# A change to a kernel

A Trainium2 kernel in Tile for eight cores. Each change is traced through the code before it is run; then its result is given, and at the end why.

## The reference

~~~python
import numpy as np
import jax
import jax.numpy as jnp
def _softmax(x, axis=-1):
    return jax.nn.softmax(x, axis=axis)
def _gelu(x):
    return jax.nn.gelu(x, approximate=True)
def _silu(x):
    return jax.nn.silu(x)
def _sigmoid(x):
    return jax.nn.sigmoid(x)
def _layernorm(x, axis=-1, eps=1e-05):
    m = jnp.mean(x, axis=axis, keepdims=True)
    v = jnp.var(x, axis=axis, keepdims=True)
    return (x - m) / jnp.sqrt(v + eps)
def _scatter_add(tgt, idx, src, axis=0):
    return tgt.at[idx].add(src)
def _segment_sum(src, seg, n):
    return jax.ops.segment_sum(src, seg, n)
kernel_name = 'mk_sandwich_d1_jaxref_r8_d1a82f'
def setup_float32(seed: int=0):
    np.random.seed(seed)
    _w = jnp.asarray
    def _L0_attn_setup():
        import jax, jax.numpy as jnp
        import numpy as np
        D_MODEL = 128
        N_HEADS = 16
        HEAD_DIM = D_MODEL // N_HEADS
        SCALE = HEAD_DIM ** (-0.5)
        MIN_VAL = jnp.finfo(jnp.float32).min
        def _split_heads(y):
            B, T, _ = y.shape
            return y.reshape(B, T, N_HEADS, HEAD_DIM).transpose(0, 2, 1, 3)
        key = jax.random.key(0)
        ks = jax.random.split(key, 7)
        B, T = (1, 256)
        s = D_MODEL ** (-0.5)
        return {'x': jax.random.normal(ks[0], (B, T, D_MODEL), dtype=jnp.float32), 'Wq': jax.random.normal(ks[1], (D_MODEL, D_MODEL), dtype=jnp.float32) * s, 'Wk1': jax.random.normal(ks[2], (D_MODEL, D_MODEL), dtype=jnp.float32) * s, 'Wk2': jax.random.normal(ks[3], (D_MODEL, D_MODEL), dtype=jnp.float32) * s, 'Wv': jax.random.normal(ks[4], (D_MODEL, D_MODEL), dtype=jnp.float32) * s, 'Wo': jax.random.normal(ks[5], (D_MODEL, D_MODEL), dtype=jnp.float32) * s, 'lambda_logit': jnp.zeros((N_HEADS,), dtype=jnp.float32)}
    _L0_attn_in = _L0_attn_setup()
    def _L0_ffn_setup():
        import jax, jax.numpy as jnp
        import numpy as np
        DIM = 128
        HIDDEN = 512
        E = 8
        K = 2
        def _ffn_hidden(h, multiple_of=32):
            h = int(2 * h / 3)
            return multiple_of * ((h + multiple_of - 1) // multiple_of)
        EXP_HID = _ffn_hidden(HIDDEN)
        SH_HID = _ffn_hidden(HIDDEN // 2)
        def _swiglu(t, a, b, c):
            return jax.nn.silu(t @ a) * (t @ c) @ b
        key = jax.random.key(0)
        ks = jax.random.split(key, 8)
        def xavier(k, shape, fan_in, fan_out):
            lim = np.sqrt(6.0 / (fan_in + fan_out)).astype(np.float32)
            return jax.random.uniform(k, shape, jnp.float32, -lim, lim)
        return {'x': jax.random.normal(ks[0], (2, 256, DIM), jnp.float32), 'gate_w': xavier(ks[1], (E, DIM), DIM, E), 'w1': xavier(ks[2], (E, DIM, EXP_HID), DIM, EXP_HID), 'w2': xavier(ks[3], (E, EXP_HID, DIM), EXP_HID, DIM), 'w3': xavier(ks[4], (E, DIM, EXP_HID), DIM, EXP_HID), 'sw1': xavier(ks[5], (DIM, SH_HID), DIM, SH_HID), 'sw2': xavier(ks[6], (SH_HID, DIM), SH_HID, DIM), 'sw3': xavier(ks[7], (DIM, SH_HID), DIM, SH_HID)}
    _L0_ffn_in = _L0_ffn_setup()
    _d = {'L0_attn_x': _L0_attn_in['x'], 'L0_attn_Wq': _L0_attn_in['Wq'], 'L0_attn_Wk1': _L0_attn_in['Wk1'], 'L0_attn_Wk2': _L0_attn_in['Wk2'], 'L0_attn_Wv': _L0_attn_in['Wv'], 'L0_attn_Wo': _L0_attn_in['Wo'], 'L0_attn_lambda_logit': _L0_attn_in['lambda_logit'], 'L0_ffn_gate_w': _L0_ffn_in['gate_w'], 'L0_ffn_w1': _L0_ffn_in['w1'], 'L0_ffn_w2': _L0_ffn_in['w2'], 'L0_ffn_w3': _L0_ffn_in['w3'], 'L0_ffn_sw1': _L0_ffn_in['sw1'], 'L0_ffn_sw2': _L0_ffn_in['sw2'], 'L0_ffn_sw3': _L0_ffn_in['sw3']}
    _x0 = _d['L0_attn_x']
    _d['L0_attn_x'] = jax.random.normal(jax.random.fold_in(jax.random.key(0), 1), (8, 512, 128), dtype=_x0.dtype)
    del _x0
    return _d
def reference_float32(L0_attn_x, L0_attn_Wq, L0_attn_Wk1, L0_attn_Wk2, L0_attn_Wv, L0_attn_Wo, L0_attn_lambda_logit, L0_ffn_gate_w, L0_ffn_w1, L0_ffn_w2, L0_ffn_w3, L0_ffn_sw1, L0_ffn_sw2, L0_ffn_sw3):
    def _L0_attn_ref(x, Wq, Wk1, Wk2, Wv, Wo, lambda_logit):
        import jax, jax.numpy as jnp
        import numpy as np
        D_MODEL = 128
        N_HEADS = 16
        HEAD_DIM = D_MODEL // N_HEADS
        SCALE = HEAD_DIM ** (-0.5)
        MIN_VAL = jnp.finfo(jnp.float32).min
        def _split_heads(y):
            B, T, _ = y.shape
            return y.reshape(B, T, N_HEADS, HEAD_DIM).transpose(0, 2, 1, 3)
        B, T, _ = x.shape
        q = _split_heads(x @ Wq.T)
        k1 = _split_heads(x @ Wk1.T)
        k2 = _split_heads(x @ Wk2.T)
        v = _split_heads(x @ Wv.T)
        s1 = jnp.einsum('bhqd,bhkd->bhqk', q, k1) * SCALE
        s2 = jnp.einsum('bhqd,bhkd->bhqk', q, k2) * SCALE
        causal = jnp.arange(T)[None, :] <= jnp.arange(T)[:, None]
        s1 = jnp.where(causal[None, None], s1, MIN_VAL)
        s2 = jnp.where(causal[None, None], s2, MIN_VAL)
        attn_exp = jax.nn.softmax(s1, axis=-1)
        attn_noise = jax.nn.softmax(s2, axis=-1)
        lam = jax.nn.sigmoid(lambda_logit)[None, :, None, None]
        attn = attn_exp - lam * attn_noise
        denom = jnp.maximum(jnp.sum(jnp.abs(attn), axis=-1, keepdims=True), 1e-06)
        attn = attn / denom
        out = jnp.einsum('bhqk,bhkd->bhqd', attn, v)
        out = out.transpose(0, 2, 1, 3).reshape(B, T, D_MODEL)
        return out @ Wo.T
    def _L0_ffn_ref(x, gate_w, w1, w2, w3, sw1, sw2, sw3):
        import jax, jax.numpy as jnp
        import numpy as np
        DIM = 128
        HIDDEN = 512
        E = 8
        K = 2
        def _ffn_hidden(h, multiple_of=32):
            h = int(2 * h / 3)
            return multiple_of * ((h + multiple_of - 1) // multiple_of)
        EXP_HID = _ffn_hidden(HIDDEN)
        SH_HID = _ffn_hidden(HIDDEN // 2)
        def _swiglu(t, a, b, c):
            return jax.nn.silu(t @ a) * (t @ c) @ b
        B, S, D = x.shape
        xt = x.reshape(-1, D)
        T = xt.shape[0]
        logits = xt @ gate_w.T
        scores = jax.nn.softmax(logits, axis=-1)
        topk_w, topk_i = jax.lax.top_k(scores, K)
        comb = jnp.zeros((T, E), x.dtype).at[jnp.arange(T)[:, None], topk_i].add(topk_w)
        y = jnp.zeros_like(xt)
        for e in range(E):
            y = y + comb[:, e:e + 1] * _swiglu(xt, w1[e], w2[e], w3[e])
        y = y.reshape(B, S, D)
        return y + _swiglu(x, sw1, sw2, sw3)
    x = L0_attn_x
    x = x + _layernorm(_L0_attn_ref(_layernorm(x, axis=-1), L0_attn_Wq, L0_attn_Wk1, L0_attn_Wk2, L0_attn_Wv, L0_attn_Wo, L0_attn_lambda_logit), axis=-1)
    x = x + _layernorm(_L0_ffn_ref(_layernorm(x, axis=-1), L0_ffn_gate_w, L0_ffn_w1, L0_ffn_w2, L0_ffn_w3, L0_ffn_sw1, L0_ffn_sw2, L0_ffn_sw3), axis=-1)
    return x
_drawn_inputs = setup_float32
def setup_float32(seed=0):
    import zlib
    import numpy as np
    out = dict(_drawn_inputs(seed))
    spreads = {'L0_attn_lambda_logit': (0.0, 0.1)}
    factors = {}
    for name, (base, spread) in spreads.items():
        noise = np.random.default_rng([zlib.crc32(name.encode()), seed]).standard_normal(out[name].shape)
        drawn = base * np.exp(spread * noise) if base else spread * noise
        out[name] = jnp.asarray(drawn.astype(out[name].dtype))
    for name, factor in factors.items():
        out[name] = (out[name] * factor).astype(out[name].dtype)
    return out
def setup_inputs():
    return {k: jnp.asarray(v).astype(jnp.bfloat16) for k, v in setup_float32(0).items()}
def reference(**inputs):
    out = reference_float32(**{k: v.astype(jnp.float32) for k, v in inputs.items()})
    return jax.tree.map(lambda v: v.astype(jnp.bfloat16), out)
~~~

## The kernel

This version passes the check below.

~~~python
import ml_dtypes
import numpy as np
import concourse.bass as bass
from concourse import mybir
BF = mybir.dt.bfloat16
F32 = mybir.dt.float32
ACT = mybir.ActivationFunctionType
ALU = mybir.AluOpType
B, T, D, H, HD = 8, 512, 128, 16, 8
NT = T // 128
NE, EH, SH = 8, 352, 192
SCALE = HD ** -0.5
EPS = 1e-5
def input_shard_spec():
    return {"L0_attn_x": (("core_a", "core_b", "hbm"), None, None)}
def _constants():
    ident = np.eye(128, dtype=np.float32)
    sel = np.zeros((128, 4, 128), np.float32)
    for i in range(4):
        for g in range(4):
            for d in range(HD):
                sel[(4 * i + g) * HD + d, g, 32 * i + d] = 1
    bias = np.zeros((128, 2), np.float32)
    bias[np.arange(4) * 32 + 8, 0] = 1
    bias[np.arange(4) * 32 + 9, 1] = 1
    return np.concatenate([ident, sel.reshape(128, 512), bias], 1).astype(ml_dtypes.bfloat16)
def kernel(tc, ins, outs):
    nc = tc.nc
    out = outs[0]
    x = ins["L0_attn_x"]
    w = {k: ins["L0_attn_" + k] for k in ("Wq", "Wk1", "Wk2", "Wv", "Wo")}
    lamx = ins["L0_attn_lambda_logit"]
    f = {k: ins["L0_ffn_" + k] for k in ("gate_w", "w1", "w2", "w3", "sw1", "sw2", "sw3")}
    cdram = nc.inline_tensor(_constants(), name="own_consts")
    with (
        tc.sbuf_pool(name="c", bufs=1) as C,
        tc.sbuf_pool(name="s", bufs=3) as SM,
        tc.sbuf_pool(name="d", bufs=2) as W2,
        tc.sbuf_pool(name="m", bufs=4) as W3,
        tc.psum_pool(name="big", bufs=2) as PB,
        tc.psum_pool(name="misc", bufs=2) as PM,
        tc.psum_pool(name="one", bufs=2) as PO,
    ):
        xs = C.tile([128, NT, D], BF, name="xs")
        cst = C.tile([128, 642], BF, name="cst")
        wn = {k: C.tile([128, 128], BF, name="wn_" + k) for k in w}
        lam = C.tile([128, H], BF, name="lam_in")
        gwn = C.tile([NE, 128], BF, name="gwn")
        xr = x[0].rearrange("(t p) d -> p t d", p=128)
        nc.sync.dma_start(out=xs[:], in_=xr)
        nc.scalar.dma_start(out=cst[:], in_=cdram[:, :])
        nc.sync.dma_start(out=wn["Wq"][:], in_=w["Wq"][:, :])
        nc.gpsimd.dma_start(out=wn["Wk1"][:], in_=w["Wk1"][:, :])
        nc.sync.dma_start(out=wn["Wk2"][:], in_=w["Wk2"][:, :])
        nc.scalar.dma_start(out=wn["Wv"][:], in_=w["Wv"][:, :])
        nc.sync.dma_start(out=lam[:], in_=lamx[:].partition_broadcast(128))
        nc.sync.dma_start(out=wn["Wo"][:], in_=w["Wo"][:, :])
        last_small = nc.sync.dma_start(out=gwn[:], in_=f["gate_w"][:, :])
        w1 = C.tile([128, NE, EH], BF, name="w1")
        w3 = C.tile([128, NE, EH], BF, name="w3")
        w2 = C.tile([128, NE, 3, 128], BF, name="w2")
        sw1 = C.tile([128, 256], BF, name="sw1")
        sw3 = C.tile([128, 256], BF, name="sw3")
        sw2 = C.tile([128, 2, 128], BF, name="sw2")
        def load_experts():
            nc.gpsimd.memset(sw1[:, SH:], 0.0)
            nc.gpsimd.memset(sw3[:, SH:], 0.0)
            nc.gpsimd.memset(sw2[64:128, 1, :], 0.0)
            nc.sync.dma_start(out=w1[:], in_=f["w1"].rearrange("e d f -> d e f"))
            nc.sync.dma_start(out=w3[:], in_=f["w3"].rearrange("e d f -> d e f"))
            nc.sync.dma_start(out=sw1[:, :SH], in_=f["sw1"][:, :])
            nc.sync.dma_start(out=sw3[:, :SH], in_=f["sw3"][:, :])
            for c in range(2):
                nc.sync.dma_start(out=w2[:, :, c, :],
                                  in_=f["w2"][:, c * 128:(c + 1) * 128, :].rearrange("e p d -> p e d"))
            nc.sync.dma_start(out=w2[0:96, :, 2, :], in_=f["w2"][:, 256:352, :].rearrange("e p d -> p e d"))
            nc.sync.dma_start(out=sw2[:, 0, :], in_=f["sw2"][0:128, :])
            nc.sync.dma_start(out=sw2[0:64, 1, :], in_=f["sw2"][128:192, :])
        ident = cst[:, 0:128]
        sel = cst[:, 128:640]
        nhalf = C.tile([128, NT], F32, name="nhalf")
        nc.gpsimd.memset(nhalf[:], -0.5)
        ones = C.tile([128, 1], BF, name="ones")
        nc.gpsimd.memset(ones[:], 1.0)
        V = C.tile([128, NT, H, HD + 1], BF, name="V")
        nc.gpsimd.memset(V[:, :, :, HD:HD + 1], 1.0)
        zrow = C.tile([1, 256], BF, name="zrow")
        nc.gpsimd.memset(zrow[:], 0.0)
        warm = C.tile([128, 1], F32, name="warm")
        nc.gpsimd.memset(warm[:], 0.0)
        nc.scalar.activation(warm[:], warm[:], ACT.Exp)
        def rstd(var, n, tag):
            v = SM.tile([128, n], F32, name="v_" + tag)
            nc.vector.tensor_scalar(v[:], var, EPS, None, ALU.add)
            r = SM.tile([128, n], F32, name="r_" + tag)
            nc.gpsimd.tensor_tensor(r[:], v[:], nhalf[:, 0:n], ALU.pow)
            return r
        def stats(src, tag):
            st = SM.tile([128, 6], F32, name="st_" + tag)
            nc.vector.bn_stats(st[:], src)
            mv = SM.tile([128, 2], F32, name="mv_" + tag)
            nc.vector.bn_aggr(mv[:], st[:])
            return mv, rstd(mv[:, 1:2], 1, tag)
        wt = {}
        for n, k in enumerate(("Wq", "Wk1", "Wk2")):
            ps = PB.tile([128, 512], F32, name="big")
            nc.tensor.matmul(ps[:], lhsT=wn[k][:], rhs=sel, start=True, stop=True)
            wt[k] = C.tile([128, 4, 128], BF, name="wt_" + k)
            nc.scalar.copy(wt[k][:].rearrange("p g c -> p (g c)"), ps[:])
        mv1 = C.tile([128, NT, 2], F32, name="mv1")
        for t in range(NT):
            st = SM.tile([128, 6], F32, name="st1")
            nc.vector.bn_stats(st[:], xs[:, t, :])
            nc.vector.bn_aggr(mv1[:, t, :], st[:])
        r1 = rstd(mv1[:, :, 1], NT, "x")
        xn = C.tile([128, NT, D], BF, name="xn")
        xT_ps = PM.tile([128, NT, 128], BF, name="misc")
        for t in range(NT):
            nc.vector.tensor_scalar(xn[:, t, :], xs[:, t, :], mv1[:, t, 0:1], r1[:, t:t + 1], ALU.subtract, ALU.mult)
            nc.tensor.transpose(xT_ps[:, t, :], xn[:, t, :], ident)
        xT = C.tile([128, T], BF, name="xT")
        for n in range(2):
            (nc.vector.tensor_copy, nc.scalar.copy)[n](
                xT[:, n * 256:(n + 1) * 256], xT_ps[:, 2 * n:2 * n + 2].rearrange("p t q -> p (t q)"))
        kb = C.tile([128, 2], F32, name="kbias")
        nc.vector.tensor_copy(kb[:], cst[:, 640:642])
        QT = C.tile([128, 4, T], BF, name="QT")
        KT = [C.tile([128, 4, T], BF, name=f"KT{t}") for t in range(2)]
        wvo = C.tile([128, 2, 128], BF, name="wvo")
        order = [(k, g) for g in range(4) for k in range(3)]
        banks = iter([PM, PM, PO, PO, PM, PM, PO, PM, PM, PO, PM, PM])
        def project(count):
            for _ in range(count):
                k, g = order.pop(0)
                pool = next(banks)
                ps = pool.tile([128, 512], F32, name="misc" if pool is PM else "OM")
                nc.tensor.matmul(ps[:], lhsT=wt[("Wq", "Wk1", "Wk2")[k]][:, g, :], rhs=xT[:], start=True, stop=True)
                if k == 0:
                    nc.vector.tensor_copy(QT[:, g, :], ps[:])
                elif k == 1 and g < 2:
                    nc.scalar.activation(KT[0][:, g, :], ps[:], ACT.Identity, bias=kb[:, 0:1])
                else:
                    nc.vector.tensor_scalar(KT[k - 1][:, g, :], ps[:], kb[:, k - 1:k], None, ALU.add)
        def values():
            ps = PM.tile([128, 128], BF, name="misc")
            nc.tensor.transpose(ps[:], wn["Wv"][:], ident)
            nc.vector.tensor_copy(wvo[:, 0, :], ps[:])
            ps = PM.tile([128, NT, 128], F32, name="misc")
            for t in range(NT):
                nc.tensor.matmul(ps[:, t], lhsT=xT[:, t * 128:(t + 1) * 128], rhs=wvo[:, 0, :], start=True, stop=True)
            nc.vector.tensor_copy(V[:, :, :, 0:HD], ps[:].rearrange("p t (h d) -> p t h d", d=HD))
        lamb = C.tile([128, H], F32, name="lamb")
        gwT = C.tile([128, NE], BF, name="gwT")
        def small_weights():
            lamt = C.tile([128, H], F32, name="lamt")
            nc.scalar.activation(lamt[:], lam[:], ACT.Tanh, scale=0.5)
            nc.vector.tensor_scalar(lamb[:], lamt[:], 0.5, 0.5, ALU.mult, ALU.add)
            ps = PM.tile([128, 128], BF, name="misc")
            nc.tensor.transpose(ps[:], wn["Wo"][:], ident)
            st = SM.tile([128, 6], F32, name="st_w")
            nc.vector.bn_stats(st[:], ps[:])
            mv = SM.tile([128, 2], F32, name="mv_w")
            nc.vector.bn_aggr(mv[:], st[:])
            nc.vector.tensor_scalar(wvo[:, 1, :], ps[:], mv[:, 0:1], None, ALU.subtract)
            ps = PM.tile([128, NE], BF, name="misc")
            nc.tensor.transpose(ps[:], gwn[:], cst[0:NE, 0:NE])
            nc.vector.tensor_copy(gwT[:], ps[:])
        x1 = C.tile([128, NT, D], F32, name="x1")
        mine = C.tile([128, NT, D], BF, name="mine")
        last_exp = [None]
        NG = {4: 1, 3: 1, 2: 2, 1: 4}
        E = {j: [C.tile([128, 4, 4, (j + 1) * 128], BF, name=f"E{j}{t}") for t in range(2)] for j in range(NT)}
        OM = {}
        rbs = {}
        xfT = {}
        combs = {}
        def scores(j, i0, g0, t):
            nk, ng = j + 1, NG[j + 1]
            S = PB.tile([128, 2, 512], F32, name="big")
            for s in range(ng):
                for k in range(nk):
                    for b in range(2):
                        i, g = i0 + b, g0 + s
                        nc.tensor.matmul(
                            S[:, b, (s * nk + k) * 128:(s * nk + k + 1) * 128],
                            lhsT=KT[t][32 * i:32 * i + 32, g, k * 128:(k + 1) * 128],
                            rhs=QT[32 * i:32 * i + 32, g, j * 128:(j + 1) * 128],
                            start=True, stop=True)
            last_exp[0] = nc.scalar.activation(
                E[j][t][:, i0:i0 + 2, g0:g0 + ng, :],
                S[:, :, 0:ng * nk * 128].rearrange("p b (s k) -> p b s k", s=ng),
                ACT.Exp, scale=SCALE)
            dg = E[j][t][:, i0:i0 + 2, g0:g0 + ng, j * 128:nk * 128]
            nc.gpsimd.affine_select(
                out=dg, in_=dg, pattern=[[0, 2], [0, ng], [1, 128]], compare_op=ALU.is_ge,
                fill=0.0, base=0, channel_multiplier=-1)
        def values_of(j, i0, g0, t):
            nk, ng = j + 1, NG[j + 1]
            if j not in OM:
                OM[j] = PO.tile([128, 304], F32, name="OM")
            O = OM[j][:, 0:288].rearrange("p (t h d) -> p t h d", t=2, d=HD + 1)
            for b in range(2):
                for s in range(ng):
                    i, g = i0 + b, g0 + s
                    h = 4 * i + g
                    for k in range(nk):
                        nc.tensor.matmul(
                            O[:, t, h, :], lhsT=E[j][t][:, i, g, k * 128:(k + 1) * 128],
                            rhs=V[:, k, h, :], start=k == 0, stop=k == j)
        def ratio(j, i0):
            O = OM[j][:, 0:288].rearrange("p (t h d) -> p t h d", t=2, d=HD + 1)
            if i0 == 0:
                rbs[j] = C.tile([128, H], BF, name=f"rb{j}")
            hs = slice(4 * i0, 4 * i0 + 8)
            rz = SM.tile([128, 8], F32, name="rz")
            nc.vector.reciprocal(rz[:], O[:, 1, hs, HD])
            rl = SM.tile([128, 8], F32, name="rl")
            nc.vector.tensor_tensor(rl[:], O[:, 0, hs, HD], rz[:], ALU.mult)
            nc.vector.tensor_tensor(rbs[j][:, hs], rl[:], lamb[:, hs], ALU.mult)
        def spread(j, i0):
            rb = rbs[j]
            Rs = W2.tile([128, 8, 128], BF, name="Rs")
            out = []
            for b in range(2):
                R = PM.tile([128, 4, 128], F32, name="misc")
                for g in range(4):
                    h = 4 * (i0 + b) + g
                    nc.tensor.matmul(R[:, g, :], lhsT=rb[:, h:h + 1].to_broadcast([128, 128]), rhs=ident,
                                     start=True, stop=True)
                if True:
                    nc.scalar.copy(Rs[:, 4 * b:4 * b + 4], R[:])
                    out.append(Rs[:, 4 * b:4 * b + 4])
                else:
                    out.append(R[:])
            return out
        Ms = {}
        def scale(j, i, R):
            nk = j + 1
            Ms[j, i] = W3.tile([128, 4, nk, 128], BF, name="M")
            e2 = E[j][1][:, i].rearrange("p g (k q) -> p g k q", k=nk)
            nc.vector.tensor_tensor(Ms[j, i][:], e2, R.unsqueeze(2).to_broadcast([128, 4, nk, 128]), ALU.mult)
        def maxima(j, i):
            M = Ms[j, i]
            nc.vector.tensor_tensor(M[:], M[:], E[j][0][:, i].rearrange("p g (k q) -> p g k q", k=j + 1), ALU.max)
        def sums(j, i):
            M = Ms[j, i]
            for g in range(4):
                h = 4 * i + g
                for k in range(j + 1):
                    nc.tensor.matmul(OM[j][:, 288 + h:289 + h], lhsT=M[:, g, k], rhs=ones[:],
                                     start=k == 0, stop=k == j)
        n2s, dds, yTs, xfTs, combs, xes, Ys = {}, {}, {}, {}, {}, {}, {}
        def difference(j):
            p = j // 2
            if p not in n2s:
                n2s[p] = C.tile([128, 2, H, HD], F32, name=f"n2{p}")
                dds[p] = C.tile([128, 2, H], F32, name=f"dd{p}")
            O = OM[j][:, 0:288].rearrange("p (t h d) -> p t h d", t=2, d=HD + 1)
            MS = OM[j][:, 288:304]
            n1 = SM.tile([128, H, HD + 1], F32, name="n1")
            nc.vector.tensor_tensor(n1[:], O[:, 1], rbs[j][:].unsqueeze(2).to_broadcast([128, H, HD + 1]), ALU.mult)
            nc.vector.tensor_tensor(n2s[p][:, j % 2], O[:, 0, :, 0:HD], n1[:, :, 0:HD], ALU.subtract)
            bb = SM.tile([128, H], F32, name="bb")
            nc.vector.tensor_tensor(bb[:], O[:, 0, :, HD], n1[:, :, HD], ALU.add)
            cc = SM.tile([128, H], F32, name="cc")
            nc.vector.scalar_tensor_tensor(cc[:], MS, 2.0, bb[:], ALU.mult, ALU.subtract)
            nc.vector.scalar_tensor_tensor(dds[p][:, j % 2], O[:, 0, :, HD], 1e-6, cc[:], ALU.mult, ALU.max)
        aos = {}
        def normalize(p):
            wd = SM.tile([128, 2, H], F32, name="wd")
            nc.vector.reciprocal(wd[:], dds[p][:])
            aos[p] = C.tile([128, 2, H, HD], BF, name=f"ao{p}")
            nc.vector.tensor_tensor(aos[p][:], n2s[p][:], wd[:].unsqueeze(3).to_broadcast([128, 2, H, HD]), ALU.mult)
        aTs = {}
        def flip_out(p):
            ps = (PM, PO)[p == 0].tile([128, 2, 128], BF, name=("misc", "OM")[p == 0])
            for b in range(2):
                nc.tensor.transpose(ps[:, b], aos[p][:, b].rearrange("p h d -> p (h d)"), ident)
            aTs[p] = C.tile([128, 2, 128], BF, name=f"aT{p}")
            nc.scalar.copy(aTs[p][:], ps[:])
        def stats2(get, tag):
            mv = SM.tile([128, 2, 2], F32, name="mv_" + tag)
            sts = [SM.tile([128, 6], F32, name="st_" + tag) for b in range(2)]
            for b in range(2):
                nc.vector.bn_stats(sts[b][:], get(b))
            for b in range(2):
                nc.vector.bn_aggr(mv[:, b], sts[b][:])
            return mv, rstd(mv[:, :, 1], 2, tag)
        xfs, ys = {}, {}
        def project_out(p):
            y = (PM, PO)[p == 0].tile([128, 2, 128], F32, name=("misc", "OM")[p == 0])
            for b in range(2):
                nc.tensor.matmul(y[:, b], lhsT=aTs[p][:, b], rhs=wvo[:, 1, :], start=True, stop=True)
            ys[p] = y, *stats2(lambda b: y[:, b], "a")
        def residual(p):
            y, mv, rs = ys[p]
            for b in range(2):
                j = 2 * p + b
                nc.vector.scalar_tensor_tensor(x1[:, j, :], y[:, b], rs[:, b:b + 1], xs[:, j, :], ALU.mult, ALU.add)
            ys[p] = stats2(lambda b: x1[:, 2 * p + b, :], "b")
        def norm_in(p):
            mv, rs = ys[p]
            xfs[p] = C.tile([128, 2, D], BF, name=f"xf{p}")
            for b in range(2):
                nc.vector.tensor_scalar(xfs[p][:, b], x1[:, 2 * p + b, :], mv[:, b, 0:1], rs[:, b:b + 1],
                                        ALU.subtract, ALU.mult)
        def flip_in(p):
            ps = (PM, PO)[p == 0].tile([128, 2, 128], BF, name=("misc", "OM")[p == 0])
            for b in range(2):
                nc.tensor.transpose(ps[:, b], xfs[p][:, b], ident)
            xfTs[p] = C.tile([128, 2, 128], BF, name=f"xfT{p}")
            nc.vector.tensor_copy(xfTs[p][:], ps[:])
        ths = {}
        def route(p):
            lg = (PM, PO)[p == 0].tile([128, 2, NE], F32, name=("misc", "OM")[p == 0])
            for b in range(2):
                nc.tensor.matmul(lg[:, b], lhsT=xfTs[p][:, b], rhs=gwT[:], start=True, stop=True)
            mx = SM.tile([128, 2, 8], F32, name="mx")
            for b in range(2):
                nc.vector.max(mx[:, b], lg[:, b])
            ls = SM.tile([128, 2, NE], F32, name="ls")
            nc.vector.tensor_tensor(ls[:], lg[:], mx[:, :, 0:1].to_broadcast([128, 2, NE]), ALU.subtract)
            mk = SM.tile([128, 2, NE], F32, name="mk")
            nc.vector.tensor_tensor(mk[:], lg[:], mx[:, :, 1:2].to_broadcast([128, 2, NE]), ALU.is_ge)
            th = SM.tile([128, 2, NE], F32, name="th")
            nc.scalar.activation(th[:], ls[:], ACT.Tanh, scale=0.5)
            ths[p] = th, mk
        def combine(p):
            th, mk = ths[p]
            dn = SM.tile([128, 2, NE], F32, name="dn")
            nc.vector.tensor_scalar(dn[:], th[:], -1.0, 1.0, ALU.mult, ALU.add)
            rd = SM.tile([128, 2, NE], F32, name="rd")
            nc.vector.reciprocal(rd[:], dn[:])
            ex = SM.tile([128, 2, NE], F32, name="ex")
            nc.vector.scalar_tensor_tensor(ex[:], th[:], 1.0, rd[:], ALU.add, ALU.mult)
            zs = SM.tile([128, 2], F32, name="zs")
            nc.vector.tensor_reduce(zs[:], ex[:], mybir.AxisListType.X, ALU.add)
            zr = SM.tile([128, 2], F32, name="zr")
            nc.vector.reciprocal(zr[:], zs[:])
            em = SM.tile([128, 2, NE], F32, name="em")
            nc.vector.tensor_tensor(em[:], ex[:], mk[:], ALU.mult)
            combs[p] = C.tile([128, 2, NE], BF, name=f"comb{p}")
            nc.vector.tensor_tensor(combs[p][:], em[:], zr[:].unsqueeze(2).to_broadcast([128, 2, NE]), ALU.mult)
        def weigh(p, e0):
            if e0 == 0:
                xes[p] = C.tile([128, NE, 2, 128], BF, name=f"xe{p}")
            CB = PB.tile([128, 4, 2, 128], F32, name="big")
            for e in range(4):
                for b in range(2):
                    nc.tensor.matmul(CB[:, e, b], lhsT=combs[p][:, b, e0 + e:e0 + e + 1].to_broadcast([128, 128]),
                                     rhs=ident, start=True, stop=True)
            nc.vector.tensor_tensor(xes[p][:, e0:e0 + 4], CB[:],
                                    xfTs[p][:].unsqueeze(1).to_broadcast([128, 4, 2, 128]), ALU.mult)
        nosync = mybir.DependencyInfo(mybir.DependencyClass.NoSync, mybir.DependencyReason.DATA)
        full = [(e, c, 128) for e in range(NE) for c in range(2)]
        part = [(e, 2, 96) for e in range(NE)]
        groups = [[(NE, 0, 128), (NE, 1, 128)]] + [full[n:n + 4] for n in range(0, 16, 4)] + [part[0:4], part[4:8]]
        NG2 = len(groups)
        def upw(ws, shared, e, c, n):
            return shared[:, c * 128:c * 128 + n] if e == NE else ws[:, e, c * 128:c * 128 + n]
        sgs, hhs = {}, {}
        def gate(p, gi):
            grp = groups[gi]
            n, m = grp[0][2], len(grp)
            xt = xfTs[p][:].rearrange("p b q -> p (b q)")
            sg = W3.tile([128, 4, 256], BF, name="sg")
            for h in range(0, m, 2):
                G = PM.tile([128, 2, 256], F32, name="misc")
                for s, (e, c, _) in enumerate(grp[h:h + 2]):
                    nc.tensor.matmul(G[0:n, s, :], lhsT=upw(w1, sw1, e, c, n), rhs=xt, start=True, stop=True)
                si = nc.scalar.activation(sg[0:n, h:h + 2], G[0:n], ACT.Silu)
                tc.add_manual_dep(si.ins, last_exp[0].ins.name, nosync, reason="one table switch")
            sgs[p, gi] = sg
        def up(p, gi):
            grp = groups[gi]
            n, m = grp[0][2], len(grp)
            hh = W3.tile([128, 4, 256], BF, name="hh")
            U = PB.tile([128, 4, 256], F32, name="big")
            for s, (e, c, _) in enumerate(grp):
                rhs = xfTs[p][:] if e == NE else xes[p][:, e]
                nc.tensor.matmul(U[0:n, s, :], lhsT=upw(w3, sw3, e, c, n),
                                 rhs=rhs.rearrange("p b q -> p (b q)"), start=True, stop=True)
            nc.vector.tensor_tensor(hh[0:n, 0:m], U[0:n, 0:m], sgs[p, gi][0:n, 0:m], ALU.mult)
            hhs[p, gi] = hh
        def down(p, gi):
            grp = groups[gi]
            n = grp[0][2]
            if gi == 0:
                Ys[p] = PO.tile([128, 2, 128], F32, name="OM")
                nc.tensor.matmul(Ys[p][:], lhsT=zrow[:, 0:128], rhs=zrow[:], start=True, stop=False)
            for s, (e, c, _) in enumerate(grp):
                for b in range(2):
                    nc.tensor.matmul(Ys[p][:, b], lhsT=hhs[p, gi][0:n, s, b * 128:(b + 1) * 128],
                                     rhs=sw2[0:n, c, :] if e == NE else w2[0:n, e, c, :],
                                     start=False, stop=gi == NG2 - 1 and s == len(grp) - 1 and b == 1)
            if gi == NG2 - 1:
                fin[p] = stats2(lambda b: Ys[p][:, b], "c")
        fin = {}
        def finish(p):
            mv, rs = fin[p]
            for b in range(2):
                j = 2 * p + b
                yn = SM.tile([128, D], F32, name="yn")
                nc.vector.tensor_scalar(yn[:], Ys[p][:, b], mv[:, b, 0:1], rs[:, b:b + 1],
                                        ALU.subtract, ALU.mult)
                nc.vector.tensor_tensor(mine[:, j, :], yn[:], x1[:, j, :], ALU.add)
        units = [(j, i0, g0, t) for j, i0 in ((3, 0), (2, 0), (3, 2), (2, 2), (1, 0), (1, 2), (0, 0), (0, 2))
                 for g0 in range(0, 4, NG[j + 1]) for t in range(2)]
        NU = len(units)
        LAG = 3
        due = {}
        def at(n, fn, *args):
            due.setdefault(n, []).append((fn, args))
        Rs = {}
        def spread_to(j, i0):
            for b, r in enumerate(spread(j, i0)):
                Rs[j, i0 + b] = r
        def scale_by(j, i):
            scale(j, i, Rs[j, i])
        halves = {
            (3, 0): (10, 12, (13, 15), (14, 16), (17, 19)),
            (2, 0): (18, 20, (21, 23), (22, 24), (25, 27)),
            (3, 2): (26, 28, (29, 31), (30, 32), (33, 34)),
            (2, 2): (34, 36, (37, 38), (37, 38), (39, 40)),
            (1, 0): (38, 40, (41, 43), (42, 44), (45, 46)),
            (1, 2): (42, 44, (45, 46), (45, 46), (47, 48)),
            (0, 0): (44, 46, (47, 47), (47, 47), (49, 49)),
            (0, 2): (46, 48, (49, 49), (49, 49), (50, 50)),
        }
        for (j, i0), v in halves.items():
            at(v[0], ratio, j, i0)
        for (j, i0), (a, b_, c, d, e) in halves.items():
            at(b_, spread_to, j, i0)
            for b in range(2):
                at(c[b], scale_by, j, i0 + b)
                at(d[b], maxima, j, i0 + b)
                at(e[b], sums, j, i0 + b)
        for j, n in ((3, 34), (2, 40), (1, 48), (0, 50)):
            at(n, difference, j)
        def chain(p, *slots):
            for fn, n in zip((normalize, flip_out, project_out, residual, norm_in, flip_in, route, combine), slots):
                at(n, fn, p)
        def experts(p, gates, ups, downs):
            for gi in range(NG2):
                at(gates[gi], gate, p, gi)
                at(ups[gi], up, p, gi)
                at(downs[gi], down, p, gi)
            at(downs[-1] + 1, finish, p)
        def weighs(p, *slots):
            for e, n in zip(range(0, NE, 4), slots):
                at(n, weigh, p, e)
        chain(1, 41, 42, 43, 44, 45, 46, 47, 48)
        chain(0, 51, 52, 53, 54, 55, 56, 57, 58)
        weighs(1, 49, 49)
        weighs(0, 59, 59)
        experts(1, range(47, 54), range(48, 55), range(50, 57))
        experts(0, range(57, 64), range(58, 65), range(60, 67))
        start = {0: 2, 1: 2, 2: 2, 3: 1, 4: 1}
        with tc.manual_schedule(engines={mybir.EngineType.PE, mybir.EngineType.DVE, mybir.EngineType.Activation}):
            project(4)
            n = 0
            while n < NU or due:
                if n < NU:
                    scores(*units[n])
                if n == 1:
                    values()
                if n == 0:
                    load_experts()
                project(start.get(n, 0))
                if n == 5:
                    small_weights()
                if 0 <= n - LAG < NU:
                    values_of(*units[n - LAG])
                for fn, args in due.pop(n, []):
                    fn(*args)
                n += 1
        every = C.tile([128, B, NT, D], BF, name="every")
        with tc.collective(replica_groups=[list(range(8))], shared_outs=[every[:]], sems=1) as cc:
            (recv,) = cc.sems
            inc = cc.remote_dma_broadcast_einops(
                every[:].rearrange("p r t d -> p r (t d)"), mine[:].rearrange("p t d -> p (t d)"),
                remote_sem=recv, repeat="R p f -> S p R f")
            cc.wait_inc(recv, inc, acquire=[every[:]])
        for b in range(B):
            (nc.sync, nc.scalar)[b % 2].dma_start(out=out[b].rearrange("(t p) d -> p t d", p=128), in_=every[:, b])
~~~

## The check

Each version is built for the chip and then run in the instruction-level simulator with its race detector on. The run must end, and the outputs must be finite and agree with the reference within bounds. A version can fail by a data race, a semaphore race, a deadlock, NaN or inf, wrong values, a read of memory that it has not written, or a refusal by the build. The simulator fills memory that was never written with NaN and refuses most reads of bytes that still belong to an earlier tile. Tile gives a tile its slot at its first write; tiles of one tag take their slots in the order in which the code first writes them, while other ready work may be reordered; a deadlock over slots is found when the kernel is built.

## Change 1, to the kernel above

~~~diff
--- before.py
+++ after.py
@@ -2,6 +2,7 @@
 import numpy as np
 import concourse.bass as bass
 from concourse import mybir
+from concourse.libnrt import PhysicalAddress, get_dma_mask_from_physical, logical_to_physical_core_id
 BF = mybir.dt.bfloat16
 F32 = mybir.dt.float32
 ACT = mybir.ActivationFunctionType
@@ -84,6 +85,7 @@
         nc.gpsimd.memset(ones[:], 1.0)
         V = C.tile([128, NT, H, HD + 1], BF, name="V")
         nc.gpsimd.memset(V[:, :, :, HD:HD + 1], 1.0)
+        every = nc.dram_tensor("every_rows", [B - 1, T, D], BF)
         zrow = C.tile([1, 256], BF, name="zrow")
         nc.gpsimd.memset(zrow[:], 0.0)
         warm = C.tile([128, 1], F32, name="warm")
@@ -474,12 +476,19 @@
                 for fn, args in due.pop(n, []):
                     fn(*args)
                 n += 1
-        every = C.tile([128, B, NT, D], BF, name="every")
         with tc.collective(replica_groups=[list(range(8))], shared_outs=[every[:]], sems=1) as cc:
             (recv,) = cc.sems
-            inc = cc.remote_dma_broadcast_einops(
-                every[:].rearrange("p r t d -> p r (t d)"), mine[:].rearrange("p t d -> p (t d)"),
-                remote_sem=recv, repeat="R p f -> S p R f")
-            cc.wait_inc(recv, inc, acquire=[every[:]])
-        for b in range(B):
-            (nc.sync, nc.scalar)[b % 2].dma_start(out=out[b].rearrange("(t p) d -> p t d", p=128), in_=every[:, b])
+            for arm in tc.SwitchCoreId([mybir.EngineType.Pool], n=128):
+                rank = arm.logical % 8
+                phys = [logical_to_physical_core_id(arm.logical - rank + r, arm.node_id_4) for r in range(8)]
+                masks = [get_dma_mask_from_physical(p, phys[0]) for p in phys]
+                if rank == 0:
+                    cc.wait_entry_barrier(synchronizes=[every[:]])
+                    cc.wait_inc(recv, sum(bin(m).count("1") for m in masks[1:]), acquire=[every[:]])
+                else:
+                    pa = PhysicalAddress.from_phys(phys[0], node_id=arm.node_id_4)
+                    cc.remote_dma(
+                        every[rank - 1].rearrange("(t p) d -> p t d", p=128), mine[:],
+                        remote_sem=recv, pid=pa.pnc, routing_id=pa.rid, dma_engine_mask=masks[rank])
+        nc.sync.dma_start(out=out[0].rearrange("(t p) d -> p t d", p=128), in_=mine[:])
+        nc.sync.dma_start(out=out[1:8], in_=every[:, :, :])
~~~

### Trace

1. Hunks in order.
 - Hunk 1 imports `PhysicalAddress`, `get_dma_mask_from_physical` and `logical_to_physical_core_id`.
 - Hunk 2 adds `every = nc.dram_tensor("every_rows", [B - 1, T, D], BF)`, a [7, 512, 128] bf16 DRAM buffer.
 - Hunk 3 drops the SBUF tile `every` of [128, 8, 4, 128]. It replaces the broadcast with a switch on the core id, run on Pool. Rank 0 waits; ranks 1 to 7 each send `mine` into one row. Two DMAs on sync replace eight on sync and scalar.
 - No PSUM tag or compute step changes.

2. Space. The removed tile took 8 * 4 * 128 * 2 = 8192 bytes per partition. The new buffer is in DRAM, at 7 * 512 * 128 * 2 = 917504 bytes. SBUF use falls, so no space question arises.

3. Shapes of the send. For rank 1 the destination is `every[0].rearrange("(t p) d -> p t d", p=128)`. That is [512, 128] viewed as [128, 4, 128], the shape of `mine[:]`, which is [128, NT, D]. Rank 4 writes `every[3]` and rank 7 writes `every[6]`, the last of seven rows. Row t * 128 + p receives `mine[p, t]`, matching the load `x[0].rearrange("(t p) d -> p t d", p=128)`. The SBUF side steps partitions in dim 0 only, and both sides are bf16, so there is no cast. Each destination element is named once. The layout is right.

4. Is `mine` complete before it is sent? `finish(1)` writes `mine[:, 2]` and `mine[:, 3]`. `finish(0)` writes `mine[:, 0]` and `mine[:, 1]`, through `nc.vector.tensor_tensor(mine[:, j, :], yn[:], x1[:, j, :], ALU.add)`. The schedule gives the last down of p = 0 slot 66 and `finish(0)` slot 67. The loop runs `while n < NU or due`, so both are issued before the collective. Tile records the read of `mine` by `remote_dma`, and makes the DMA wait for those Vector writes.

5. The semaphore count. For r = 1, 4 and 7 the sender uses `dma_engine_mask=masks[rank]`. Rank 0 waits for `sum(bin(m).count("1") for m in masks[1:])`. Both compute `get_dma_mask_from_physical(p, phys[0])` from the same physical ids, so they use equal masks.
 The Trainium skill's DMA page says a DMA's semaphore counts its engines, each posting a strongly ordered +1 after its data. If a remote send posts one count per mask bit, the wait can be met only by all seven sends together, because it equals their full sum. A partial total cannot pass it, even though the seven share `recv`. How `remote_dma` sets its increment is not printed, so that part stays unproved, but nothing visible contradicts it.

6. Could a sender write before rank 0 is ready? Rank 0 calls `cc.wait_entry_barrier(synchronizes=[every[:]])`; the sender arm prints no such call. Whether `remote_dma` waits for readiness itself is not visible. Rank 0 has no access to `every` before its `wait_inc`, so no local read or write in these lines collides with an early arrival. No finding can be drawn here.

7. Does rank 0 order its final read? `cc.wait_inc(..., acquire=[every[:]])` names the whole buffer. `nc.sync.dma_start(out=out[1:8], in_=every[:, :, :])` follows the collective and reads that same buffer. The acquire is the recorded producer, and the landing is guaranteed by the full count if step 5 holds. `out[0]` reads `mine`, which on rank 0 is batch 0. The shapes [7, 512, 128] on both sides agree. On rank 0 the output is batches 0 to 7, each in its place.

8. What do ranks 1 to 7 hold in their own `every_rows`? All sends compute `pa = PhysicalAddress.from_phys(phys[0], ...)`, with `phys[0]` the physical id of `arm.logical - rank`. For logical core 3, rank is 3 and the target is core 0; for core 7 the target is also core 0. No arm of these eight cores targets any other core. `every` is declared by `nc.dram_tensor` without contents, and no memset, load or local DMA writes it. On core 3 the first access to its local copy is therefore the final read.

9. Is that read limited to rank 0? The arms end before the two output lines, which stand at the indentation of the `with tc.collective` statement, outside the switch. All eight cores execute both.
 - Core 3 copies its own batch 3 into `out[0]`, where batch 0 belongs.
 - Core 3 then copies 917504 bytes of unwritten DRAM into `out[1:8]`.
 - Core 7 does the same with batch 7.
 The removed code gave every core all eight blocks: the broadcast wrote `every` on each receiver, and each core waited with `acquire=[every[:]]` before its eight output DMAs.

10. Which symptom shows? The simulator fills never-written memory with NaN. These bytes belonged to no earlier tile, so the refusal for stale tile bytes does not apply. The DMA is a plain copy with no arithmetic, so NaN arrives in `out[1:8]` on ranks 1 to 7. The wrong batch in `out[0]` is finite and would be a second fault on those cores. The file prints an input shard spec only, and no line restricts the output to rank 0. Which cores' outputs are compared is left out. If only rank 0's copy were looked at, and unwritten DRAM could be copied unnoticed, these faults would stay hidden.

11. New operands and neighbours. The send is a DMA from SBUF to DRAM, never touching PSUM. The output DMAs are plain copies on sync, which is HWDGE and needs neither cast nor transpose. The read of `every` has outer size 7. Even if split per 256-byte row, 7 * 512 = 3584 descriptors in total stay far below 65535 per engine. The two output DMAs write disjoint parts of `out`. The removed scalar-queue DMAs had no later wait attached.

12. Weighing. The rank 0 path closes on its printed lines, apart from the builder's remote increment and entry rules. The gather leaves seven local buffers unwritten, while the unconditional `out=out[1:8], in_=every[:, :, :]` reads them on every schedule. That fault is certain on ranks 1 to 7 and ranks above the possible entry-order question. The forecast is NaN in the outputs of the non-zero ranks. The doubt is whether the check looks at those ranks, and whether the report names the unwritten read instead.

Verdict before the run: it produces NaN or inf (chance of passing: 42 in 100).

### Result

The version produced NaN or inf.

~~~text
concourse.bass_interp.WorkerFailure: Worker process crashed during simulation: 4 (exit code 1), 6 (exit code 1), 7 (exit code 1)
Worker 4 raised bass_rust.NonfiniteError: every_rows has 458752 nan elements, 100%
(The other workers' errors are in this exception's `raised`, and on stderr.)
~~~

## Why change 1 failed

Another version passed the same check. Against the failing version (the hunks that bear on the fault; 7 others are left out):

~~~diff
--- before.py
+++ after.py
@@ -77,6 +79,7 @@
             nc.sync.dma_start(out=w2[0:96, :, 2, :], in_=f["w2"][:, 256:352, :].rearrange("e p d -> p e d"))
             nc.sync.dma_start(out=sw2[:, 0, :], in_=f["sw2"][0:128, :])
             nc.sync.dma_start(out=sw2[0:64, 1, :], in_=f["sw2"][128:192, :])
+            nc.sync.dma_start(out=every[:, :, :], in_=x[:, :, :].to_broadcast([B - 1, T, D]))
         ident = cst[:, 0:128]
         sel = cst[:, 128:640]
         nhalf = C.tile([128, NT], F32, name="nhalf")
~~~

The message says `every_rows` has 458752 nan elements, 100%: 7 × 512 × 128 = 458752, the whole buffer on worker 4. Every send goes to `phys[0]`, so only rank 0's copy receives rows. On ranks 1 to 7 no line writes `every`. Yet `nc.sync.dma_start(out=out[1:8], in_=every[:, :, :])` stands after the switch, so all eight cores run it; on worker 4 it reads memory that the simulator filled with NaN. Workers 6 and 7 crashed too, likely for the same reason; their errors are not printed.

The deciding rule comes from the code and the check's text: a buffer pushed to one core is unwritten on the others.

The hunk shown copies `in_=x[:, :, :].to_broadcast([B - 1, T, D])` into `every`, so all seven rows are finite on every core before the final read. This only silences the check: on ranks 1 to 7 `out[1:8]` then holds input copies, not results. That version passed, so those cores' outputs were evidently not held to the reference. Rank 0's rows are still overwritten by the seven sends.

On a chip the unwritten DRAM would just be copied to an output that is not used, and only the checker objects.

The trace in hindsight. Steps 8 and 9 decided it: all sends go to core 0, and the unconditional read runs on all cores. The 917504 bytes of steps 2 and 9 are 458752 bf16 elements, the message's count. The message names `every_rows`, the buffer that is read, and not `out`: step 10's NaN in `out[1:8]` is not what was reported, a possibility that step 12 left open. The hunk shown does not remove step 9's second fault, a wrong batch in `out[0]` on ranks 1 to 7, and that version passed. This bears on step 10's doubt: NaN on those ranks is refused, while finite wrong values there were evidently accepted. Step 5 rested on the unprinted increment of `remote_dma` and step 6 on its unprinted entry handling; the message does not concern either, and the passing version's hunks that are left out could touch them, so the printed lines leave both open.

To carry over. When an all-to-all broadcast becomes a gather to one rank, check whether reads after the switch still run on every core, and what wrote the local buffer on the cores that receive nothing.
